# Attention and cross-attention bias adds moved from TensorE rank-1 matmuls to GpSimd and VectorE, and one expert step reordered

A Trainium2 kernel in raw Bass, reviewed for correctness before it was run.

## The reference

~~~python
import numpy as np
import jax
import jax.numpy as jnp
def _softmax(x, axis=-1):
    return jax.nn.softmax(x, axis=axis)
def _gelu(x):
    return jax.nn.gelu(x, approximate=True)
def _silu(x):
    return jax.nn.silu(x)
def _sigmoid(x):
    return jax.nn.sigmoid(x)
def _layernorm(x, axis=-1, eps=1e-05):
    m = jnp.mean(x, axis=axis, keepdims=True)
    v = jnp.var(x, axis=axis, keepdims=True)
    return (x - m) / jnp.sqrt(v + eps)
def _scatter_add(tgt, idx, src, axis=0):
    return tgt.at[idx].add(src)
def _segment_sum(src, seg, n):
    return jax.ops.segment_sum(src, seg, n)
kernel_name = 'mk_decoder_postln_d1_seqx_r8_c9b5de'
def setup_inputs(seed: int=0):
    np.random.seed(seed)
    _w = jnp.asarray
    def _rec_inputs():
        import jax
        import jax.numpy as jnp
        _rk = jax.random.key(seed)
        x = -0.0002928 + 1 * jax.random.normal(jax.random.fold_in(_rk, 1), (2, 512, 128), jnp.float32)
        _lenS = 512 - jax.random.randint(jax.random.fold_in(_rk, 7), (2,), 0, max(1, 512 // 4) + 1, jnp.int32)
        _lenS2 = 32 - jax.random.randint(jax.random.fold_in(_rk, 8), (2,), 0, max(1, 32 // 4) + 1, jnp.int32)
        _ctx_1024P = jax.random.normal(jax.random.fold_in(_rk, 11), (2, 16, 128), jnp.float32)
        _ctx_1024c = jax.random.dirichlet(jax.random.fold_in(_rk, 511), 0.3 * jnp.ones((16,), jnp.float32), (2, 32))
        _ctx_1024t = jnp.einsum('bsk,bkd->bsd', _ctx_1024c, _ctx_1024P)
        _ctx_1024t = _ctx_1024t * jax.lax.rsqrt(jnp.mean(jnp.square(_ctx_1024t)) + 1e-12) * 0.953939
        ctx_1024 = 0.00222621 + 0.99962 * (_ctx_1024t + 0.3 * jax.random.normal(jax.random.fold_in(_rk, 611), (2, 32, 128), jnp.float32))
        return (x, ctx_1024)
    x, ctx_1024 = _rec_inputs()
    def _L0_attn_setup():
        import jax, jax.numpy as jnp
        import numpy as np
        B, S, E, H, P = (2, 256, 128, 16, 256)
        HD = E // H
        key = jax.random.key(seed)
        ks = jax.random.split(key, 10)
        std = E ** (-0.5)
        x = jax.random.normal(ks[0], (B, S, E), jnp.float32)
        Wq = jax.random.normal(ks[1], (E, E), jnp.float32) * std
        Wk = jax.random.normal(ks[2], (E, E), jnp.float32) * std
        Wv = jax.random.normal(ks[3], (E, E), jnp.float32) * std
        Wo = jax.random.normal(ks[4], (E, E), jnp.float32) * std
        rel_key = jax.random.normal(ks[5], (P, HD), jnp.float32) * 0.02
        z = jnp.zeros((E,), jnp.float32)
        return {'x': x, 'Wq': Wq, 'bq': z, 'Wk': Wk, 'bk': z, 'Wv': Wv, 'bv': z, 'Wo': Wo, 'bo': z, 'rel_key': rel_key}
    _L0_attn_all = _L0_attn_setup()
    _L0_attn_in = {k: v for k, v in _L0_attn_all.items() if k in ('Wq', 'bq', 'Wk', 'bk', 'Wv', 'bv', 'Wo', 'bo', 'rel_key')}
    del _L0_attn_all
    def _L0_xattn_setup():
        import jax, jax.numpy as jnp
        import numpy as np
        DIM = 128
        HEADS = 16
        DIM_HEAD = 64
        INNER = HEADS * DIM_HEAD
        EPS = 1e-05
        def _split_heads(t):
            b, n, _ = t.shape
            return t.reshape(b, n, HEADS, DIM_HEAD).transpose(0, 2, 1, 3)
        key = jax.random.key(seed)
        ks = jax.random.split(key, 9)
        b, n, m = (2, 256, 32)
        s = DIM ** (-0.5)
        return {'x': jax.random.normal(ks[0], (b, n, DIM), jnp.float32), 'memories': jax.random.normal(ks[1], (b, m, DIM), jnp.float32), 'ln_g': jnp.ones((DIM,), jnp.float32), 'ln_b': jnp.zeros((DIM,), jnp.float32), 'Wq': jax.random.normal(ks[2], (DIM, INNER), jnp.float32) * s, 'Wkv': jax.random.normal(ks[3], (DIM, 2 * INNER), jnp.float32) * s, 'Wm': jax.random.normal(ks[4], (DIM, INNER), jnp.float32) * s, 'Wo': jax.random.normal(ks[5], (INNER, DIM), jnp.float32) * s, 'bo': jnp.zeros((DIM,), jnp.float32)}
    _L0_xattn_all = _L0_xattn_setup()
    _L0_xattn_in = {k: v for k, v in _L0_xattn_all.items() if k in ('ln_g', 'ln_b', 'Wq', 'Wkv', 'Wm', 'Wo', 'bo')}
    del _L0_xattn_all
    def _L0_ffn_setup():
        import jax, jax.numpy as jnp
        import numpy as np
        H = 128
        E = 8
        B, S = (4, 256)
        key = jax.random.key(seed)
        k1, k2, k3, k4 = jax.random.split(key, 4)
        x = jax.random.normal(k1, (B, S, H), dtype=jnp.float32)
        wg = jax.random.normal(k2, (H, E), dtype=jnp.float32) * 0.02
        W = jax.random.normal(k3, (E, H, H), dtype=jnp.float32) * 0.02
        b = jax.random.normal(k4, (E, H), dtype=jnp.float32) * 0.02
        return {'x': x, 'wg': wg, 'W': W, 'b': b}
    _L0_ffn_all = _L0_ffn_setup()
    _L0_ffn_in = {k: v for k, v in _L0_ffn_all.items() if k in ('wg', 'W', 'b')}
    del _L0_ffn_all
    return {'x': x, 'ctx_1024': ctx_1024, 'L0_attn_Wq': _L0_attn_in['Wq'], 'L0_attn_bq': _L0_attn_in['bq'], 'L0_attn_Wk': _L0_attn_in['Wk'], 'L0_attn_bk': _L0_attn_in['bk'], 'L0_attn_Wv': _L0_attn_in['Wv'], 'L0_attn_bv': _L0_attn_in['bv'], 'L0_attn_Wo': _L0_attn_in['Wo'], 'L0_attn_bo': _L0_attn_in['bo'], 'L0_attn_rel_key': _L0_attn_in['rel_key'], 'L0_xattn_ln_g': _L0_xattn_in['ln_g'], 'L0_xattn_ln_b': _L0_xattn_in['ln_b'], 'L0_xattn_Wq': _L0_xattn_in['Wq'], 'L0_xattn_Wkv': _L0_xattn_in['Wkv'], 'L0_xattn_Wm': _L0_xattn_in['Wm'], 'L0_xattn_Wo': _L0_xattn_in['Wo'], 'L0_xattn_bo': _L0_xattn_in['bo'], 'L0_ffn_wg': _L0_ffn_in['wg'], 'L0_ffn_W': _L0_ffn_in['W'], 'L0_ffn_b': _L0_ffn_in['b']}
def reference(x, ctx_1024, L0_attn_Wq, L0_attn_bq, L0_attn_Wk, L0_attn_bk, L0_attn_Wv, L0_attn_bv, L0_attn_Wo, L0_attn_bo, L0_attn_rel_key, L0_xattn_ln_g, L0_xattn_ln_b, L0_xattn_Wq, L0_xattn_Wkv, L0_xattn_Wm, L0_xattn_Wo, L0_xattn_bo, L0_ffn_wg, L0_ffn_W, L0_ffn_b):
    import jax
    import jax.numpy as jnp
    def _L0_attn_ref(x, Wq, bq, Wk, bk, Wv, bv, Wo, bo, rel_key):
        import jax, jax.numpy as jnp
        import numpy as np
        B, S, E, H, P = (2, 256, 128, 16, 256)
        HD = E // H
        b, s, e = x.shape
        p, hd = rel_key.shape
        h = e // hd
        scale = hd ** (-0.5)
        def split_heads(t):
            return t.reshape(b, s, h, hd).transpose(0, 2, 1, 3)
        q = split_heads(x @ Wq + bq)
        k = split_heads(x @ Wk + bk)
        v = split_heads(x @ Wv + bv)
        scores = jnp.einsum('bhid,bhjd->bhij', q, k)
        rel = jnp.einsum('bhid,pd->bhip', q, rel_key)
        i = jnp.arange(s)[:, None]
        j = jnp.arange(s)[None, :]
        rel_idx = jnp.clip(j - i + p - 1, 0, p - 1)
        bias = jnp.take_along_axis(rel, jnp.broadcast_to(rel_idx[None, None], (b, h, s, s)), axis=3)
        causal = j <= i
        logits = jnp.where(causal[None, None], (scores + bias) * scale, -jnp.inf)
        attn = jax.nn.softmax(logits, axis=-1)
        out = jnp.einsum('bhij,bhjd->bhid', attn, v)
        out = out.transpose(0, 2, 1, 3).reshape(b, s, e)
        return out @ Wo + bo
    def _L0_xattn_ref(x, memories, ln_g, ln_b, Wq, Wkv, Wm, Wo, bo):
        import jax, jax.numpy as jnp
        import numpy as np
        DIM = 128
        HEADS = 16
        DIM_HEAD = 64
        INNER = HEADS * DIM_HEAD
        EPS = 1e-05
        def _split_heads(t):
            b, n, _ = t.shape
            return t.reshape(b, n, HEADS, DIM_HEAD).transpose(0, 2, 1, 3)
        mu = jnp.mean(x, axis=-1, keepdims=True)
        var = jnp.mean(jnp.square(x - mu), axis=-1, keepdims=True)
        xn = (x - mu) * jax.lax.rsqrt(var + EPS) * ln_g + ln_b
        q = _split_heads(xn @ Wq)
        kv = xn @ Wkv
        k = _split_heads(kv[..., :INNER])
        v = _split_heads(kv[..., INNER:])
        mem = _split_heads(memories @ Wm)
        k = jnp.concatenate([k, mem], axis=2)
        v = jnp.concatenate([v, mem], axis=2)
        scale = DIM_HEAD ** (-0.5)
        dots = jnp.einsum('bhid,bhjd->bhij', q, k) * scale
        attn = jax.nn.softmax(dots, axis=-1)
        out = jnp.einsum('bhij,bhjd->bhid', attn, v)
        b, h, n, d = out.shape
        out = out.transpose(0, 2, 1, 3).reshape(b, n, h * d)
        return out @ Wo + bo
    def _L0_ffn_ref(x, wg, W, b):
        import jax, jax.numpy as jnp
        import numpy as np
        H = 128
        E = 8
        B, S = (4, 256)
        Bb, Ss, Hh = x.shape
        Ee = wg.shape[1]
        T = Bb * Ss
        C = T // Ee
        xt = x.reshape(T, Hh)
        logits = xt @ wg
        probs = jax.nn.softmax(logits, axis=-1)
        idx = jnp.argmax(probs, axis=-1)
        mask = jax.nn.one_hot(idx, Ee, dtype=xt.dtype)
        locations = jnp.cumsum(mask, axis=0) - mask
        mask = mask * (locations < C).astype(xt.dtype)
        gate = jnp.sum(probs * mask, axis=-1)
        loc_s = jnp.sum(locations * mask, axis=-1).astype(jnp.int32)
        loc_oh = jax.nn.one_hot(loc_s, C, dtype=xt.dtype)
        dispatch = mask[:, :, None] * loc_oh[:, None, :]
        combine = gate[:, None, None] * dispatch
        exp_in = jnp.einsum('tec,th->ech', dispatch, xt)
        exp_out = jnp.einsum('ech,efh->ecf', exp_in, W) + b[:, None, :]
        out = jnp.einsum('tec,ecf->tf', combine, exp_out)
        return out.reshape(Bb, Ss, Hh)
    x = _layernorm(x + _L0_attn_ref(x, L0_attn_Wq, L0_attn_bq, L0_attn_Wk, L0_attn_bk, L0_attn_Wv, L0_attn_bv, L0_attn_Wo, L0_attn_bo, L0_attn_rel_key), axis=-1)
    x = _layernorm(x + _L0_xattn_ref(x, ctx_1024, L0_xattn_ln_g, L0_xattn_ln_b, L0_xattn_Wq, L0_xattn_Wkv, L0_xattn_Wm, L0_xattn_Wo, L0_xattn_bo), axis=-1)
    x = _layernorm(x + _L0_ffn_ref(x, L0_ffn_wg, L0_ffn_W, L0_ffn_b), axis=-1)
    return x
_drawn_inputs = setup_inputs
def setup_inputs(seed=0):
    import zlib
    import numpy as np
    out = dict(_drawn_inputs(seed))
    spreads = {'L0_attn_bq': (0.0, 0.303),
     'L0_attn_bk': (0.0, 0.8),
     'L0_attn_bv': (0.0, 0.1),
     'L0_attn_bo': (0.0, 0.1),
     'L0_xattn_ln_g': (1.0, 0.2),
     'L0_xattn_ln_b': (0.0, 0.1),
     'L0_xattn_bo': (0.0, 0.1)}
    factors = {'L0_attn_rel_key': 8.0, 'L0_ffn_b': 8.0}
    for name, (base, spread) in spreads.items():
        noise = np.random.default_rng([zlib.crc32(name.encode()), seed]).standard_normal(out[name].shape)
        drawn = base * np.exp(spread * noise) if base else spread * noise
        out[name] = jnp.asarray(drawn.astype(out[name].dtype))
    for name, factor in factors.items():
        out[name] = (out[name] * factor).astype(out[name].dtype)
    return out
~~~

## The kernel before

This version passed the check below.

Parts that the change does not touch are left out, as marked.

~~~python
from contextlib import ExitStack
import concourse.bass as bass
from concourse import mybir
from concourse.alu_op_type import AluOpType as ALU
F32 = mybir.dt.float32
F32R = mybir.dt.float32r
BF16 = mybir.dt.bfloat16
ACT = mybir.ActivationFunctionType
AX = mybir.AxisListType
P = 128
NB, S, E = 2, 512, 128
T = S // P
EPS = 1e-5
NEG = -1e30
H, HD, REL = 16, 8, 256
QI = P // H
GI = 32
GT = GI // QI
G = S // GI
WIN = S - QI
TW = WIN + GI
SCALE_A = HD ** -0.5
def chunks(g):
    return -(-GI * (g + 1) // P)
TR0 = [sum(chunks(k) for k in range(g)) for g in range(G + 1)]
NTR = TR0[G]
assert NTR % 4 == 0
XD, M = 64, 32
NP = 8
KEYS = S + M
KH = KEYS // 2
NU = NP * T
SCALE_B = XD ** -0.5
NE, CAP = 8, NB * S // 8
EXPERT_BANKS = (2, 0, 6)
X2T_BANKS = (0, 5)
TT = NB * T
PREP_1 = (1, 3, 5, 7)
SETUP = (9, 11, 13)
WO_0, LN_0, APPLY_0, LN_1, APPLY_1, XN_0 = 17, 18, 20, 21, 23, 24
PIECES_0 = (25, 26, 27, 28)
LNS = ((0, "attention"), (0, "inner"), (1, "attention"), (1, "inner"), (0, "memories"), (1, "memories"))
LN_MORE = 2 * T + 1
LN_BEGIN, LN = 2 * T + 1, 3 * T + 1
N_LOADS_A, N_LOADS_B = 6, 9
OWN = (slice(0, XD), slice(XD, 2 * XD))
OTHER = OWN[::-1]
TOKENS = (slice(0, S), slice(M, KEYS))
MEMORIES = (slice(S, KEYS), slice(0, M))
MEM, Q, K, V = range(4)
Q_REP_PARTS = ((0, slice(0, P)), (0, slice(P, S)), (1, slice(0, S)))
A_PJ, V_PJ, G_PJ = 7, 10, 2
A_Q, A_K = 3, 6
V_MEM = 6
def decoder_layer(nc, x, ctx, wq, bq, wk, bk, wv, bv, wo, bo, rel, ln_g, ln_b, xwq, xwkv, xwm, xwo, xbo,
                  wg, we, be, out):
    with ExitStack() as stack:
        def sb(name, shape, dt=F32):
            return stack.enter_context(nc.sbuf_tensor(name, shape, dt))
        def sem(name):
            return stack.enter_context(nc.semaphore(name))
        ident = sb("ident", [P, P])
        ones_row = sb("ones_row", [1, P])
        ones_bf = sb("ones_bf", [P, P], BF16)
        before = sb("before", [P, P], BF16)
        head_mask = sb("head_mask", [P, H])
        quad_mask = sb("quad_mask", [P, 4])
        power = sb("power", [P, TT])
        rank = sb("rank", [P, NE])
        wqkv = sb("wqkv", [P, 3, E])
        wo_sb = sb("wo_sb", [P, E])
        bcols = sb("bcols", [P, 6])
        rel0_row = sb("rel0_row", [1, H, HD])
        rows = sb("rows", [1, 3, E])
        rel_sb = sb("rel_sb", [P, REL // P, HD])
        rel_ext = sb("rel_ext", [HD, TW + QI])
        minus_rel0 = sb("minus_rel0", [HD, 1])
        toep = sb("toep", [P, TW])
        xwo_sb = sb("xwo_sb", [P, NP, E])
        ctx_sb = sb("ctx_sb", [NB * M, E])
        ctxT = sb("ctxT", [P, NB * M])
        wg_sb = sb("wg_sb", [P, NE])
        we_sb = sb("we_sb", [P, NE, E])
        weT = sb("weT", [P, NE, E])
        be_sb = sb("be_sb", [NE, E])
        x_sb = [sb(f"x_sb{b}", [P, T, E]) for b in range(NB)]
        xT = sb("xT", [P, S])
        qT = [sb(f"qT{b}", [P, S]) for b in range(NB)]
        kT = [sb(f"kT{b}", [P, S]) for b in range(NB)]
        v_sb = [sb(f"v_sb{b}", [P, T, E]) for b in range(NB)]
        q_rep = sb("q_rep", [NB * QI * HD, H, S])
        q_heads = [sb(f"q_heads{k}", [P, GI, H]) for k in range(2)]
# ... lines 93 to 117 left out
        probTm = sb("probTm", [2 * M, P])
        outT_b = sb("outT_b", [P, NP, S])
        x2T = sb("x2T", [P, TT * P])
        lg = sb("lg", [P, TT, NE])
# ... lines 122 to 130 left out
        q_scratch = nc.dram_tensor("q_scratch", (NB, P, S), F32, kind="Internal").ap()
        bank = stack.enter_context(nc.psum_tensor("bank", [P, 8, 512], F32))
        ld_x, ld_q, ld_rel, ld_a, ld_b = [sem("ld_x0"), sem("ld_x1")], sem("ld_q"), sem("ld_rel"), sem("ld_a"), sem("ld_b")
        ld_pair = [sem("ld_pair0"), sem("ld_pair1")]
        sc_w, sc_r = [[sem(f"{name}{n}") for n in range(len(Q_REP_PARTS))] for name in ("scratch_written", "q_rep_loaded")]
        g_const, v_set, v_bias, pe_set, a_set = sem("g_const"), sem("v_set"), sem("v_bias"), sem("pe_set"), sem("a_set")
        ld_toep = sem("toeplitz_loaded")
        pe_prep, v_prep, a_prep = sem("pe_prep"), sem("v_prep"), sem("a_prep")
        g_build = sem("g_build")
        pe_sa, v_maxa, a_expa, v_rca, v_na = sem("pe_scores_a"), sem("v_max_a"), sem("a_exp_a"), sem("v_recip_a"), sem("v_norm_a")
        pe_tra, v_eva, a_eva, pe_pva, v_oa = sem("pe_transposed_a"), sem("v_evac_a"), sem("a_evac_a"), sem("pe_pv_a"), sem("v_out_a")
        pe_wo, v_za, v_zb, v_ln, g_pow = sem("pe_wo"), sem("v_resid_a"), sem("v_resid_b"), sem("v_ln"), sem("g_pow")
        pe_xn, a_xn = sem("pe_xn"), sem("a_xn")
        pe_pj, a_pj, v_pj, g_pj = sem("pe_proj"), sem("a_proj"), sem("v_proj"), sem("g_proj")
        pe_sb, v_maxb, a_expb, v_rcb, v_nb, g_nb = sem("pe_scores_b"), sem("v_max_b"), sem("a_exp_b"), sem("v_recip_b"), sem("v_norm_b"), sem("g_norm_b")
        pe_trb, v_evb, v_evm, a_evb, pe_pvb, a_ob = sem("pe_transposed_b"), sem("v_evac_b"), sem("v_evac_mem"), sem("a_evac_b"), sem("pe_pv_b"), sem("a_out_b")
        pe_wob = sem("pe_wo_b")
        pe_m, v_m, a_m = sem("pe_moe"), sem("v_moe"), sem("a_moe")
        pe_y, v_gate, v_acc, v_fin, v_lnf = sem("pe_expert"), sem("v_gate"), sem("v_acc"), sem("v_finish"), sem("v_stats_final")
        v_lnm, a_part, g_sum = sem("v_ln_final"), sem("a_part"), sem("g_sum")
        g_powf, st_out = sem("g_pow_final"), sem("stored")
        x_rows = x.rearrange("b (t p) e -> b p t e", p=P)
        out_rows = out.rearrange("b (t p) e -> p (b t) e", p=P)
        passed = {name: sem(f"passed_{name}") for name in ("pool", "pe", "dve")}
        def stand_alone(eng, name):
            eng.sem_inc(passed[name])
        block = stack.enter_context(nc.Block())
        @block.sync
        def _(sp):
            sp.dma_start(x_sb[0][:], x_rows[0]).then_inc(ld_x[0], 16)
            sp.dma_start(wqkv[:, 0, :], wq).then_inc(ld_q, 16)
            sp.dma_start(bcols[:, 0:1], bq.rearrange("(p a) -> p a", a=1)).then_inc(ld_q, 16)
            sp.dma_start(wqkv[:, 1, :], wk).then_inc(ld_a, 16)
            sp.dma_start(wqkv[:, 2, :], wv).then_inc(ld_a, 16)
            sp.dma_start(bcols[:, 1:2], bk.rearrange("(p a) -> p a", a=1)).then_inc(ld_a, 16)
            sp.dma_start(rel0_row[:], rel[0:1, :].unsqueeze(1).broadcast_to([1, H, HD])).then_inc(ld_a, 16)
            sp.dma_start(rows[:, 0, :], bv.rearrange("(a n) -> a n", a=1)).then_inc(ld_a, 16)
            sp.dma_start(rows[:, 1, :], bo.rearrange("(a n) -> a n", a=1)).then_inc(ld_a, 16)
            for b in range(NB):
                sp.wait_ge(a_prep, b + 1)
                for n, (row, part) in enumerate(Q_REP_PARTS):
                    if row == b:
                        sp.dma_start(q_scratch[b, :, part], qT[b][:, part]).then_inc(sc_w[n], 16)
                for n, (row, part) in enumerate(Q_REP_PARTS):
                    if row == b:
                        sp.wait_ge(sc_w[n], 16)
                        for i in range(b * QI, (b + 1) * QI):
                            sp.dma_start(q_rep[HD * i:HD * (i + 1), :, part],
                                         q_scratch[b, :, part].rearrange("(h d) i -> d h i", d=HD)).then_inc(sc_r[n], 16)
                if b == 0:
                    sp.dma_start(x_sb[1][:], x_rows[1]).then_inc(ld_x[1], 16)
                    sp.dma_start(wo_sb[:], wo).then_inc(ld_b, 16)
                    sp.dma_start(xwo_sb[:], xwo.rearrange("(c p) n -> p c n", p=P)).then_inc(ld_b, 16)
                    sp.dma_start(rows[:, 2, :], xbo.rearrange("(a n) -> a n", a=1)).then_inc(ld_b, 16)
                    sp.dma_start(bcols[:, 2:3], ln_g.rearrange("(p a) -> p a", a=1)).then_inc(ld_b, 16)
                    sp.dma_start(bcols[:, 3:4], ln_b.rearrange("(p a) -> p a", a=1)).then_inc(ld_b, 16)
                    sp.dma_start(ctx_sb[:], ctx.rearrange("b m e -> (b m) e")).then_inc(ld_b, 16)
                    sp.dma_start(wg_sb[:], wg).then_inc(ld_b, 16)
                    sp.dma_start(we_sb[:], we.rearrange("e f h -> f e h")).then_inc(ld_b, 16)
                    sp.dma_start(be_sb[:], be).then_inc(ld_b, 16)
            def load_pair(p, k):
                for j, src in enumerate((xwq[:, bass.ds(p * P, P)], xwkv[:, bass.ds(p * P, P)],
                                         xwkv[:, bass.ds(p * P + NP * P, P)], xwm[:, bass.ds(p * P, P)])):
                    sp.dma_start(w_pair[k][:, j, :], src).then_inc(ld_pair[k], 16)
            load_pair(0, 0)
            load_pair(1, 1)
            for b in range(NB):
                with sp.Fori(1 - b, NP // 2) as r:
                    for k in range(2):
                        sp.wait_ge(pe_pj, r * 8 + (b * 4 * NP + 4 * (k - 1)))
                        load_pair(r * 2 + k, k)
            for n in range(NB):
                sp.wait_ge(v_lnm, LN_MORE * (n + 1))
                sp.dma_start(out_rows[:, T * n:T * (n + 1), :], y_out[:, T * n:T * (n + 1), :]).then_inc(st_out, 16)
            sp.wait_ge(st_out, 16 * NB)
        @block.gpsimd
        def _(pool):
# ... lines 208 to 218 left out
            for k in range(2):
                pool.memset(q_pos[k][:], 0.0).then_inc(g_const, 1)
            pool.memset(ones_row[:], 1.0).then_inc(g_const, 1)
            for k in range(2):
                masked(q_pos[k][:].rearrange("p (t i) h -> p t i h", i=QI), -QI * HD, 1,
# ... lines 224 to 227 left out
            masked(before[:], -1, -1, [[1, P]], ALU.is_ge, 0.0, 15)
            pool.iota(rank[:], [[-1, NE]], base=NE, channel_multiplier=0, allow_small_or_imprecise_dtypes=True).then_inc(g_const, 1)
            def build(gg):
                k, b, g = gg % 2, gg // G, gg % G
# ... lines 232 to 245 left out
                rep = q_rep[part, :, GI * g:GI * (g + 1)].rearrange("p h (t i) -> p t i h", i=QI)
                pick = head_mask[part, QI * b:QI * (b + 1)].unsqueeze(1).unsqueeze(3).broadcast_to([n, GT, QI, H])
                pool.tensor_tensor(q_pos[k][0:n].rearrange("p (t i) h -> p t i h", i=QI), rep, pick,
                                   ALU.mult).then_inc(g_build, 1)
                if b > 0:
                    pool.wait_ge(g_build, 2 * gg + 2)
            def rsqrt(n):
                pool.wait_ge(v_ln, LN * n + LN_BEGIN)
                pool.tensor_tensor(rstd[:, 0:T], var_eps[:, 0:T], power[:, 0:T], ALU.pow).then_inc(g_pow, 1)
                pool.wait_ge(g_pow, n + 1)
            def normalise(u, i):
                pool.wait_ge(v_rcb, u * 2 + 1)
                stand_alone(pool, "pool")
                row = prob_b[i][:, 0, :]
                pool.tensor_scalar(row, row, stat_b[:, 2, 0:1], 1.0, ALU.mult,
                                   ALU.mult).then_inc(g_nb, 1)
            for gg in range(NB * G):
                if gg == LN_0 + 3:
                    rsqrt(0)
                if gg == LN_1 + 3:
                    rsqrt(1)
                build(gg)
            def split_q(pg, k):
                pool.wait_ge(a_pj, pg * A_PJ + A_Q)
                for h in range(2):
                    if h == 1:
                        pool.wait_ge(g_pj, pg * G_PJ + 1)
# ... lines 273 to 278 left out
                if slot != NB * NU - 1:
                    normalise(u + 1, 1 - it % 2)
                if it == 1 and (slot is None or slot < NB * NU - T):
                    pool.wait_ge(g_nb, u + 2)
                    split_q(pg + 1, 1 - k)
                if slot in (0, 1):
                    rsqrt(2 + slot)
                if slot == NU:
                    rsqrt(4)
            split_q(0, 0)
            normalise(0, 0)
            for b in range(NB):
                for it in range(T):
                    unit(b * NP, 0, it, b * NU + it)
                with pool.Fori(0, NP // 2 - 1) as r:
                    for k in (1, 0):
                        for it in range(T):
                            unit(r * 2 + (b * NP + 2 - k), k, it)
                for it in range(T):
                    unit(b * NP + NP - 1, 1, it, b * NU + NU - T + it)
            rsqrt(5)
            for t in range(TT):
                part = parts[t % 3]
                pool.wait_ge(a_part, 4 * (t + 1))
                pool.tensor_tensor(part[:, 0:2, :], part[:, 0:2, :], part[:, 2:4, :], ALU.add).then_inc(g_sum, 1)
                pool.wait_ge(g_sum, 2 * t + 1)
                pool.tensor_tensor(part[:, 0, :], part[:, 0, :], part[:, 1, :], ALU.add).then_inc(g_sum, 1)
                if t == 5 or t == TT - 1:
                    b = int(t == TT - 1)
# ... lines 308 to 311 left out
        def _(act):
# ... lines 313 to 325 left out
            def prep_q(b, n):
                act.wait_ge(pe_prep, 4 * b + 2)
                act.activation(qT[b][:], bank[:, n, :], ACT.Identity, bias=bcols[:, 4:5],
                               scale=SCALE_A).then_inc(a_prep, 1)
# ... lines 330 to 366 left out
            for gg in range(NB * G):
# ... lines 368 to 376 left out
                if gg == XN_0:
                    act.wait_ge(ld_b, 16 * N_LOADS_B)
                    xn_evac(0)
                if gg in PIECES_0[Q:]:
# ... lines 381 to 433 left out
            act.wait_ge(pe_m, 6)
            for b in range(NB):
                copy(coefT[:, b * S:(b + 1) * S], bank[0:NE, 4 + b, :], a_m)
            for t in range(1, TT):
                scaled_parts(t)
        @block.tensor
        def _(pe):
            def transpose_to(out, in_, k=P):
                return pe.transpose(out, in_, ident[0:k, 0:k])
            def add_bias(n, row):
                return pe.matmul(bank[:, n, :], ones_row[:], rows[:, row, :].unsqueeze(1).broadcast_to([1, T, E]),
                                 start=False, stop=True, skip_group_check=True)
            pe.wait_ge(ld_rel, 16)
            pe.wait_ge(g_const, 2)
            for c in range(REL // P):
                last = transpose_to(bank[0:HD, 0, c * P:(c + 1) * P], rel_sb[:, c, :])
            last.then_inc(pe_set, 1)
            def setup(n):
                if n == 0:
                    pe.wait_ge(ld_b, 16 * N_LOADS_B)
                    pe.wait_ge(v_prep, 6)
                else:
                    pe.wait_ge(a_set, n + 4)
# ... lines 457 to 462 left out
            def prep_x(b):
                pe.wait_ge(ld_x[b], 16)
                for t in range(T):
                    last = transpose_to(bank[:, 7, t * P:(t + 1) * P], x_sb[b][:, t, :])
                last.then_inc(pe_prep, 1)
            def prep(b, j, n):
                if j < 2:
                    pe.matmul(bank[:, n, :], wqkv[:, j, :], xT[:], start=True, stop=True).then_inc(pe_prep, 1)
                else:
                    for t in range(T):
                        pe.matmul(bank[:, n, t * E:(t + 1) * E], xT[:, t * P:(t + 1) * P], wqkv[:, 2, :],
                                  start=(t == 0), stop=False, skip_group_check=True)
                    add_bias(n, 0).then_inc(pe_prep, 1)
            def scores_a(gg, t):
                b, g = gg // G, gg % G
                if t == 0:
                    pe.wait_ge(g_build, 2 * (gg + 1))
                if g == 0 and t == 0:
                    pe.wait_ge(v_prep, b * 3 + 2)
                if gg == 0 and t == 0:
                    pe.wait_ge(ld_toep, 16 * QI)
                if gg > 0:
                    pe.wait_ge(a_expa, GT * (gg - 1) + t + 1)
                n = GI * (g + 1)
                q0 = GI * g + QI * t
                tile = slice(QI * t, QI * (t + 1))
                near = max(0, q0 - REL)
                if near:
                    pe.matmul(bank[:, t, 0:near], q_heads[gg % 2][:, tile, :], kT[b][:, 0:near], start=True, stop=True)
                pe.matmul(bank[:, t, near:n], q_heads[gg % 2][:, tile, :], kT[b][:, near:n], start=True, stop=False)
                pe.matmul(bank[:, t, near:n], q_pos[gg % 2][:, tile, :], toep[:, WIN - q0 + near:WIN - q0 + n],
                          start=False, stop=True).then_inc(pe_sa, 1)
            def evacuated(n):
                pe.wait_ge((v_eva, a_eva)[n % 2], n // 2 + 1)
            def transposes_a(gg, c):
# ... lines 498 to 501 left out
                if gg == 0 and c == 0:
                    pe.wait_ge(a_prep, 1)
                    pe.wait_ge(v_prep, 3)
                if n >= 2:
                    evacuated(n - 2)
# ... lines 507 to 511 left out
            def pv_a(gg, c):
# ... lines 513 to 516 left out
                if gg == G and c == 0:
                    pe.wait_ge(v_prep, 6)
                rows_n = min(P, GI * (g + 1) - P * c)
                for q in range(4):
                    moving = probT_a[0:rows_n, c, :].rearrange("p (i h) -> p i h", h=H)[:, :, 4 * q:4 * q + 4]
                    last = pe.matmul(bank[32 * q:32 * q + 32, 6, 0:P], v_sb[b][0:rows_n, c, 32 * q:32 * q + 32],
                                     moving, start=(c == 0), stop=(c == chunks(g) - 1),
                                     tile_position=(0, 32 * q))
                if c == chunks(g) - 1:
                    last.then_inc(pe_pva, 1)
            def wo_a(b):
                pe.wait_ge(v_oa, 2 * G * (b + 1))
                for t in range(T):
                    pe.matmul(bank[:, 7, t * E:(t + 1) * E], outT_a[b][:, t * P:(t + 1) * P], wo_sb[:],
                              start=(t == 0), stop=False, skip_group_check=True)
                add_bias(7, 1).then_inc(pe_wo, 1)
            def xn_transposes(b):
                pe.wait_ge(v_ln, LN * (2 * b + 2))
                for t in range(T):
                    last = transpose_to(bank[:, 7, t * P:(t + 1) * P], x1n[:, t, :])
                last.then_inc(pe_xn, 1)
            def piece(pg, k, row, j, n=7, tiles=range(T)):
                first = isinstance(pg, int) and pg == 0
                if j == MEM:
                    memories = ctxT[:, row * M:(row + 1) * M]
                    pe.wait_ge(ld_pair[k], pg * 32 + (2 - k) * 32)
                    pe.matmul(bank[:, n, 2 * P:2 * P + M], w_pair[k][:, 3, :], memories, start=True, stop=True)
                    pe.matmul(bank[0:M, n, 3 * P:4 * P], memories, w_pair[k][:, 3, :], start=True,
                              stop=True).then_inc(pe_pj, 1)
                if j == Q:
                    if not first:
                        pe.wait_ge(a_pj, pg * A_PJ)
                    pe.matmul(bank[:, n, :], w_pair[k][:, 0, :], xnT[row][:], start=True, stop=True).then_inc(pe_pj, 1)
                if j == K:
                    pe.wait_ge(a_pj, pg * A_PJ + A_Q)
                    pe.matmul(bank[:, n, :], w_pair[k][:, 1, :], xnT[row][:], start=True, stop=True).then_inc(pe_pj, 1)
                if j == V:
                    if tiles[0] == 0:
# ... lines 555 to 571 left out
            prep_x(0)
            pe.wait_ge(v_prep, 1)
            pe.wait_ge(ld_q, 2 * 16)
            prep(0, 0, 4)
            pe.wait_ge(ld_a, 16 * N_LOADS_A)
            pe.wait_ge(g_const, 10)
            pe.matmul(bank[:, 1, 0:1], rel0_row[:].rearrange("a h d -> a (h d)"), ones_row[:, 0:1], start=True, stop=True)
# ... lines 579 to 583 left out
            for gg in range(NB * G):
                if gg == PREP_1[0]:
                    prep_x(1)
                if gg == PREP_1[1]:
                    pe.wait_ge(v_prep, 4)
                    prep(1, 0, 7)
                if gg == PREP_1[2]:
                    pe.wait_ge(a_prep, 2)
                    prep(1, 1, 7)
                if gg == PREP_1[3]:
                    pe.wait_ge(v_prep, 5)
                    prep(1, 2, 7)
                if gg in SETUP:
# ... lines 597 to 624 left out
            pv_a(NB * G - 1, chunks(G - 1) - 1)
            def wo_b(pairs, tiles):
                for p in pairs:
                    for t in tiles:
                        pe.matmul(bank[:, 7, t * E:(t + 1) * E], outT_b[:, p, t * P:(t + 1) * P],
                                  xwo_sb[:, p, :], start=(p == 0 and t == 0), stop=False, skip_group_check=True)
            def unit(pg, k, row, it, slot=None):
# ... lines 632 to 638 left out
                for h in range(2):
# ... lines 640 to 649 left out
                    if h == 1 and it == 0 and (slot is None or slot < NB * NU - T):
                        piece(pg + 1, 1 - k, (slot + T) // NU if slot is not None else row, MEM, 6)
                    if h == 1:
                        last = transpose_to(bank[0:2 * M, 6, P:2 * P], prob_b[it % 2][:].rearrange("p h n -> p (h n)")[:, S:S + 2 * M])
                    last.then_inc(pe_trb, 1)
                    if slot == 0 and h == 0:
                        pe.wait_ge(a_pj, A_PJ)
                        wo_a(1)
                    if slot == NU and h == 0:
                        pe.wait_ge(a_pj, (NP + 1) * A_PJ)
                        pe.wait_ge(a_ob, NU)
                        wo_b(range(NP), range(T))
                        add_bias(7, 2).then_inc(pe_wob, 1)
                next_scores(1)
                if slot == 0:
                    pe.wait_ge(v_za, 2)
                if slot == NU:
                    pe.wait_ge(v_zb, 1)
                if slot is None or slot < NB * NU - T:
                    piece(pg + 1, 1 - k, (slot + T) // NU if slot is not None else row, (Q, K, V, V)[it],
                          tiles=range(2 * it - 4, 2 * it - 2) if it > 1 else ())
                else:
                    if it == 0:
                        pe.wait_ge(a_pj, NB * NP * A_PJ)
                        pe.wait_ge(a_ob, u)
                    wo_b(range(NP - 1), (it, ))
                pe.wait_ge(v_evb, u + 1)
                pe.wait_ge(v_evm, u + 1)
# ... lines 678 to 683 left out
                for c in range(T):
                    for h in range(2):
                        last = pe.matmul(bank[OWN[h], 6, 0:P], v_pair[k][:, c, OWN[h]], probT_b[h][:, c, :],
                                         start=False, stop=(c == T - 1), tile_position=(0, XD * h), skip_group_check=True)
                last.then_inc(pe_pvb, 1)
                if slot == 3:
# ... lines 690 to 692 left out
            for b in range(NB):
                for it in range(T):
                    unit(b * NP, 0, b, it, b * NU + it)
                with pe.Fori(0, NP // 2 - 1) as r:
                    for k in (1, 0):
                        for it in range(T):
                            unit(r * 2 + (b * NP + 2 - k), k, b, it)
                for it in range(T):
                    unit(b * NP + NP - 1, 1, b, it, b * NU + NU - T + it)
            pe.wait_ge(a_ob, NB * NU)
            wo_b((NP - 1, ), range(T))
            add_bias(7, 2).then_inc(pe_wob, 1)
            def experts(t):
                if t >= 3:
                    pe.wait_ge(v_acc, 4 * (t - 2))
                    pe.wait_ge(a_part, 4 * (t - 2))
                for c in range(2):
                    last = pe.matmul(bank[:, EXPERT_BANKS[t % 3] + c, :], x2T[:, t * P:(t + 1) * P],
                                     weT[:, 4 * c:4 * c + 4, :].rearrange("p e f -> p (e f)"), start=True, stop=True)
                last.then_inc(pe_y, 1)
            for b in range(NB):
                pe.wait_ge(v_ln, (len(LNS) - 1 + b) * LN)
                for t in range(T):
                    last = transpose_to(bank[:, X2T_BANKS[b], t * P:(t + 1) * P], x2[:, b * T + t, :])
                last.then_inc(pe_m, 1)
                pe.wait_ge(a_m, b + 1)
                for t in range(b * T, (b + 1) * T):
                    last = pe.matmul(bank[:, 4, t * NE:(t + 1) * NE], x2T[:, t * P:(t + 1) * P], wg_sb[:],
                                     start=True, stop=True)
                last.then_inc(pe_m, 1)
                experts(b)
            pe.wait_ge(v_m, 8)
            pe.wait_ge(g_const, 17)
            for t in range(TT - 1):
                pe.matmul(bank[:, 5, (t + 1) * NE:TT * NE], ones_bf[:],
                          chosen_bf[:, t:t + 1, :].broadcast_to([P, TT - 1 - t, NE]),
                          start=(t == 0), stop=False, skip_group_check=True)
            pe.matmul(bank[:, 5, 0:TT * NE], before[:], chosen_bf[:].rearrange("p t e -> p (t e)"),
                      start=False, stop=True, skip_group_check=True).then_inc(pe_m, 1)
            pe.wait_ge(v_zb, NB)
            experts(2)
            pe.wait_ge(v_m, 10)
            for t in range(TT):
                last = transpose_to(bank[0:NE, 4 + t // 4, (t % 4) * P:(t % 4 + 1) * P], coef[:, t, :])
            last.then_inc(pe_m, 1)
            pe.wait_ge(a_m, 5)
            for t in range(TT):
                last = pe.matmul(bank[:, 4 + t // 4, (t % 4) * P:(t % 4 + 1) * P], coefT[:, t * P:(t + 1) * P],
                                 be_sb[:], start=True, stop=True)
            last.then_inc(pe_m, 1)
            for t in range(3, TT):
                experts(t)
        @block.vector
        def _(dve):
            dve.wait_ge(ld_q, 2 * 16)
            dve.tensor_scalar(bcols[:, 4:5], bcols[:, 0:1], SCALE_A, None, ALU.mult).then_inc(v_set, 1)
            dve.wait_ge(g_const, 5)
            dve.tensor_reduce(quad_mask[:], head_mask[:].rearrange("p (c q) -> p q c", q=4), AX.X,
                              ALU.add).then_inc(v_set, 1)
            def prep_x(b):
                dve.wait_ge(pe_prep, b * 4 + 1)
                dve.tensor_copy(xT[:], bank[:, 7, :]).then_inc(v_prep, 1)
            def prep_k(b, n):
                dve.wait_ge(pe_prep, b * 4 + 3)
                if b == 0:
                    dve.tensor_tensor(bcols[:, 5:6], bank[:, 1, 0:1], bcols[:, 1:2], ALU.add).then_inc(v_bias, 1)
                    dve.wait_ge(v_bias, 1)
                dve.tensor_scalar(kT[b][:], bank[:, n, :], bcols[:, 5:6], None, ALU.add).then_inc(v_prep, 1)
            def prep_v(b, n):
                dve.wait_ge(pe_prep, b * 4 + 4)
                dve.tensor_copy(v_sb[b][:], bank[:, n, :].rearrange("p (t e) -> p t e", e=E)).then_inc(v_prep, 1)
            def max_a(gg, t):
                dve.wait_ge(pe_sa, GT * gg + t + 1)
                dve.tensor_reduce(stat_a[:, 0, gg % 2, t:t + 1], bank[:, t, 0:GI * (gg % G + 1)], AX.X, ALU.max,
                                  negate=True).then_inc(v_maxa, 1)
            def normalise_a(gg, t):
                dve.wait_ge(a_expa, GT * gg + t + 1)
                dve.reciprocal(stat_a[:, 2, gg % 2, t:t + 1], stat_a[:, 1, gg % 2, t:t + 1]).then_inc(v_rca, 1)
                dve.wait_ge(v_rca, GT * gg + t + 1)
                row = prob_a[gg % 2][:, t, 0:GI * (gg % G + 1)]
                dve.tensor_scalar(row, row, stat_a[:, 2, gg % 2, t:t + 1], None, ALU.mult).then_inc(v_na, 1)
            def ln_begin(i, src):
                v0 = LN * i
                for t in range(T):
                    dve.bn_stats(stats[:, t, :], src[:, t, :]).then_inc(v_ln, 1)
                for t in range(T):
                    dve.wait_ge(v_ln, v0 + t + 1)
                    dve.bn_aggr(moments[:, t, :], stats[:, t, :]).then_inc(v_ln, 1)
                dve.wait_ge(v_ln, v0 + 2 * T)
                dve.tensor_scalar(var_eps[:, 0:T], moments[:, 0:T, 1], EPS, None, ALU.add).then_inc(v_ln, 1)
            def ln_apply(i, src, out):
                dve.wait_ge(g_pow, i + 1)
                for t in range(T):
                    dve.tensor_scalar(out[:, t, :], src[:, t, :], moments[:, t, 0:1], rstd[:, t:t + 1],
                                      ALU.subtract, ALU.mult).then_inc(v_ln, 1)
                dve.wait_ge(v_ln, LN * (i + 1))
            def row_tiles(tile, b):
                return tile[:, b * T:(b + 1) * T, :]
            def residual_a(b):
                dve.wait_ge(pe_wo, b + 1)
                dve.tensor_tensor(row_tiles(z, b), bank[:, 7, :].rearrange("p (t e) -> p t e", e=E), x_sb[b][:],
                                  ALU.add).then_inc(v_za, 1)
                dve.wait_ge(v_za, b + 1)
            def residual_b(b):
                dve.wait_ge(pe_wob, b + 1)
                dve.tensor_tensor(row_tiles(z, b), bank[:, 7, :].rearrange("p (t e) -> p t e", e=E), x1[b][:],
                                  ALU.add).then_inc(v_zb, 1)
                dve.wait_ge(v_zb, b + 1)
            def piece(pg, k, j, n=7):
                if j == MEM:
                    dve.wait_ge(pe_pj, pg * 4 + 1)
                    for h in range(2):
                        dve.tensor_copy(k_split[k][OWN[h], h, MEMORIES[h]], bank[OWN[h], n, 2 * P:2 * P + M]).then_inc(v_pj, 1)
                    for h in range(2):
# ... lines 807 to 822 left out
            def max_b(u, h):
                dve.wait_ge(pe_sb, u * 2 + (h + 1))
                dve.tensor_reduce(stat_b[:, 0, h:h + 1], bank[:, 2 * h:2 * h + 2, 0:KH], AX.XY, ALU.max,
                                  negate=True).then_inc(v_maxb, 1)
            def recip_b(u, h, i):
                dve.wait_ge(a_expb, u * 2 + (h + 1))
# ... lines 829 to 833 left out
            def take_out(gg):
                b, g = gg // G, gg % G
                dve.wait_ge(pe_pva, gg + 1)
                dve.tensor_tensor(o_masked[:], bank[:, 6, 0:P].rearrange("p (i q) -> p i q", q=4),
                                  quad_mask[:].unsqueeze(1).broadcast_to([P, GI, 4]), ALU.mult).then_inc(v_oa, 1)
                dve.wait_ge(v_oa, 2 * gg + 1)
                dve.tensor_reduce(outT_a[b][:, GI * g:GI * (g + 1)], o_masked[:], AX.X, ALU.add).then_inc(v_oa, 1)
            prep_x(0)
            prep_k(0, 5)
# ... lines 843 to 958 left out
            step(dve.tensor_copy(chosen_bf[:], chosen[:]), 8)
            dve.tensor_reduce(tok[:, 2, :], ex[:], AX.X, ALU.add).then_inc(v_gate, 1)
            dve.wait_ge(v_gate, 1)
            dve.reciprocal(tok[:, 2, :], tok[:, 2, :]).then_inc(v_gate, 1)
# ... lines 963 to 970 left out
            def accumulate(t, e):
# ... lines 972 to 976 left out
                dve.scalar_tensor_tensor(out=z[:, t, :], in0=y, scalar=coef[:, t, e:e + 1],
                                         in1=(z if e else x2)[:, t, :], op0=ALU.mult,
                                         op1=ALU.add).then_inc(v_acc, 1)
            def finish(t, n):
                if n == 0:
                    dve.wait_ge(g_sum, 2 * (t + 1))
                    dve.wait_ge(v_acc, 4 * (t + 1))
                    dve.tensor_tensor(z[:, t, :], z[:, t, :], parts[t % 3][:, 0, :], ALU.add).then_inc(v_fin, 1)
                if n == 1:
                    dve.wait_ge(pe_m, 7)
                    dve.wait_ge(v_fin, 2 * t + 1)
                    dve.tensor_tensor(z[:, t, :], bank[:, 4 + t // 4, (t % 4) * P:(t % 4 + 1) * P], z[:, t, :],
                                      ALU.add).then_inc(v_fin, 1)
                if n == 2:
                    dve.wait_ge(v_fin, 2 * t + 2)
                    dve.bn_stats(stats[:, t, :], z[:, t, :]).then_inc(v_lnf, 1)
            def last_ln_begin(b):
# ... lines 994 to 997 left out
                dve.tensor_scalar(var_eps[:, b * T:(b + 1) * T], moments[:, b * T:(b + 1) * T, 1], EPS, None,
                                  ALU.add).then_inc(v_lnm, 1)
            def last_ln_apply(b):
                dve.wait_ge(g_powf, b + 1)
# ... lines 1002 to 1016 left out
_INS = ['x', 'ctx_1024', 'L0_attn_Wq', 'L0_attn_bq', 'L0_attn_Wk', 'L0_attn_bk', 'L0_attn_Wv', 'L0_attn_bv',
        'L0_attn_Wo', 'L0_attn_bo', 'L0_attn_rel_key', 'L0_xattn_ln_g', 'L0_xattn_ln_b', 'L0_xattn_Wq',
        'L0_xattn_Wkv', 'L0_xattn_Wm', 'L0_xattn_Wo', 'L0_xattn_bo', 'L0_ffn_wg', 'L0_ffn_W', 'L0_ffn_b']
def kernel(**inputs):
# ... lines 1021 to 1025 left out
    for name in _INS:
        a = np.ascontiguousarray(inputs[name])
        arrays[f"in_{name}"] = a
        args.append(nc.dram_tensor(f"in_{name}", a.shape, mybir.dt.from_np(a.dtype), kind="ExternalInput").ap())
    out = nc.dram_tensor("out_x", (NB, S, E), F32, kind="ExternalOutput").ap()
# ... lines 1031 to 1033 left out
~~~

## The change

The change takes most of the ones-times-bias matmuls off TensorE. The biases are loaded broadcast over 128 partitions: VectorE adds `bv` while it evacuates V, and GpSimd folds `bo` into `x_sb` and, for batch 0, `xbo` into `x1[0]` ahead of the residual adds. Batch 1's `xbo` stays a matmul at the tail. `experts(3)` is also issued before the wait on the coefficient copies, so that TensorE has work during that wait.

~~~diff
--- before.py
+++ after.py
@@ -35,15 +35,16 @@
 EXPERT_BANKS = (2, 0, 6)
 X2T_BANKS = (0, 5)
 TT = NB * T
 PREP_1 = (1, 3, 5, 7)
+X_PLUS_BO = (10, 14)
 SETUP = (9, 11, 13)
 WO_0, LN_0, APPLY_0, LN_1, APPLY_1, XN_0 = 17, 18, 20, 21, 23, 24
 PIECES_0 = (25, 26, 27, 28)
 LNS = ((0, "attention"), (0, "inner"), (1, "attention"), (1, "inner"), (0, "memories"), (1, "memories"))
 LN_MORE = 2 * T + 1
 LN_BEGIN, LN = 2 * T + 1, 3 * T + 1
-N_LOADS_A, N_LOADS_B = 6, 9
+N_LOADS_A, N_LOADS_B = 5, 11
 OWN = (slice(0, XD), slice(XD, 2 * XD))
 OTHER = OWN[::-1]
 TOKENS = (slice(0, S), slice(M, KEYS))
 MEMORIES = (slice(S, KEYS), slice(0, M))
@@ -70,9 +71,10 @@
         wqkv = sb("wqkv", [P, 3, E])
         wo_sb = sb("wo_sb", [P, E])
         bcols = sb("bcols", [P, 6])
         rel0_row = sb("rel0_row", [1, H, HD])
-        rows = sb("rows", [1, 3, E])
+        bias_rows = sb("bias_rows", [P, 3, E])
+        xbo_row = sb("xbo_row", [1, E])
         rel_sb = sb("rel_sb", [P, REL // P, HD])
         rel_ext = sb("rel_ext", [HD, TW + QI])
         minus_rel0 = sb("minus_rel0", [HD, 1])
         toep = sb("toep", [P, TW])
@@ -136,8 +138,9 @@
         g_const, v_set, v_bias, pe_set, a_set = sem("g_const"), sem("v_set"), sem("v_bias"), sem("pe_set"), sem("a_set")
         ld_toep = sem("toeplitz_loaded")
         pe_prep, v_prep, a_prep = sem("pe_prep"), sem("v_prep"), sem("a_prep")
         g_build = sem("g_build")
+        g_bias = sem("g_bias")
         pe_sa, v_maxa, a_expa, v_rca, v_na = sem("pe_scores_a"), sem("v_max_a"), sem("a_exp_a"), sem("v_recip_a"), sem("v_norm_a")
         pe_tra, v_eva, a_eva, pe_pva, v_oa = sem("pe_transposed_a"), sem("v_evac_a"), sem("a_evac_a"), sem("pe_pv_a"), sem("v_out_a")
         pe_wo, v_za, v_zb, v_ln, g_pow = sem("pe_wo"), sem("v_resid_a"), sem("v_resid_b"), sem("v_ln"), sem("g_pow")
         pe_xn, a_xn = sem("pe_xn"), sem("a_xn")
@@ -163,10 +166,9 @@
             sp.dma_start(wqkv[:, 1, :], wk).then_inc(ld_a, 16)
             sp.dma_start(wqkv[:, 2, :], wv).then_inc(ld_a, 16)
             sp.dma_start(bcols[:, 1:2], bk.rearrange("(p a) -> p a", a=1)).then_inc(ld_a, 16)
             sp.dma_start(rel0_row[:], rel[0:1, :].unsqueeze(1).broadcast_to([1, H, HD])).then_inc(ld_a, 16)
-            sp.dma_start(rows[:, 0, :], bv.rearrange("(a n) -> a n", a=1)).then_inc(ld_a, 16)
-            sp.dma_start(rows[:, 1, :], bo.rearrange("(a n) -> a n", a=1)).then_inc(ld_a, 16)
+            sp.dma_start(bias_rows[:, 0, :], bv.rearrange("(a n) -> a n", a=1).broadcast_to([P, E])).then_inc(ld_a, 16)
             for b in range(NB):
                 sp.wait_ge(a_prep, b + 1)
                 for n, (row, part) in enumerate(Q_REP_PARTS):
                     if row == b:
@@ -180,9 +182,12 @@
                 if b == 0:
                     sp.dma_start(x_sb[1][:], x_rows[1]).then_inc(ld_x[1], 16)
                     sp.dma_start(wo_sb[:], wo).then_inc(ld_b, 16)
                     sp.dma_start(xwo_sb[:], xwo.rearrange("(c p) n -> p c n", p=P)).then_inc(ld_b, 16)
-                    sp.dma_start(rows[:, 2, :], xbo.rearrange("(a n) -> a n", a=1)).then_inc(ld_b, 16)
+                    sp.dma_start(xbo_row[:], xbo.rearrange("(a n) -> a n", a=1)).then_inc(ld_b, 16)
+                    for n, row in ((1, bo), (2, xbo)):
+                        sp.dma_start(bias_rows[:, n, :],
+                                     row.rearrange("(a n) -> a n", a=1).broadcast_to([P, E])).then_inc(ld_b, 16)
                     sp.dma_start(bcols[:, 2:3], ln_g.rearrange("(p a) -> p a", a=1)).then_inc(ld_b, 16)
                     sp.dma_start(bcols[:, 3:4], ln_b.rearrange("(p a) -> p a", a=1)).then_inc(ld_b, 16)
                     sp.dma_start(ctx_sb[:], ctx.rearrange("b m e -> (b m) e")).then_inc(ld_b, 16)
                     sp.dma_start(wg_sb[:], wg).then_inc(ld_b, 16)
@@ -258,9 +263,17 @@
                 stand_alone(pool, "pool")
                 row = prob_b[i][:, 0, :]
                 pool.tensor_scalar(row, row, stat_b[:, 2, 0:1], 1.0, ALU.mult,
                                    ALU.mult).then_inc(g_nb, 1)
+            def add_bias(tile, n):
+                pool.tensor_tensor(tile[:], tile[:], bias_rows[:, n:n + 1, :].broadcast_to([P, T, E]),
+                                   ALU.add).then_inc(g_bias, 1)
             for gg in range(NB * G):
+                if gg in X_PLUS_BO:
+                    b = X_PLUS_BO.index(gg)
+                    pool.wait_ge(pe_prep, 4 * b + 1)
+                    pool.wait_ge(ld_b, 16 * N_LOADS_B)
+                    add_bias(x_sb[b], 1)
                 if gg == LN_0 + 3:
                     rsqrt(0)
                 if gg == LN_1 + 3:
                     rsqrt(1)
@@ -284,8 +297,11 @@
                 if slot in (0, 1):
                     rsqrt(2 + slot)
                 if slot == NU:
                     rsqrt(4)
+            pool.wait_ge(v_ln, 2 * LN)
+            add_bias(x1[0], 2)
+            pool.wait_ge(g_bias, 3)
             split_q(0, 0)
             normalise(0, 0)
             for b in range(NB):
                 for it in range(T):
@@ -439,10 +455,10 @@
         @block.tensor
         def _(pe):
             def transpose_to(out, in_, k=P):
                 return pe.transpose(out, in_, ident[0:k, 0:k])
-            def add_bias(n, row):
-                return pe.matmul(bank[:, n, :], ones_row[:], rows[:, row, :].unsqueeze(1).broadcast_to([1, T, E]),
+            def add_xbo(n):
+                return pe.matmul(bank[:, n, :], ones_row[:], xbo_row[:].unsqueeze(1).broadcast_to([1, T, E]),
                                  start=False, stop=True, skip_group_check=True)
             pe.wait_ge(ld_rel, 16)
             pe.wait_ge(g_const, 2)
             for c in range(REL // P):
@@ -469,11 +485,11 @@
                 if j < 2:
                     pe.matmul(bank[:, n, :], wqkv[:, j, :], xT[:], start=True, stop=True).then_inc(pe_prep, 1)
                 else:
                     for t in range(T):
-                        pe.matmul(bank[:, n, t * E:(t + 1) * E], xT[:, t * P:(t + 1) * P], wqkv[:, 2, :],
-                                  start=(t == 0), stop=False, skip_group_check=True)
-                    add_bias(n, 0).then_inc(pe_prep, 1)
+                        last = pe.matmul(bank[:, n, t * E:(t + 1) * E], xT[:, t * P:(t + 1) * P], wqkv[:, 2, :],
+                                         start=True, stop=True)
+                    last.then_inc(pe_prep, 1)
             def scores_a(gg, t):
                 b, g = gg // G, gg % G
                 if t == 0:
                     pe.wait_ge(g_build, 2 * (gg + 1))
@@ -526,11 +542,11 @@
                     last.then_inc(pe_pva, 1)
             def wo_a(b):
                 pe.wait_ge(v_oa, 2 * G * (b + 1))
                 for t in range(T):
-                    pe.matmul(bank[:, 7, t * E:(t + 1) * E], outT_a[b][:, t * P:(t + 1) * P], wo_sb[:],
-                              start=(t == 0), stop=False, skip_group_check=True)
-                add_bias(7, 1).then_inc(pe_wo, 1)
+                    last = pe.matmul(bank[:, 7, t * E:(t + 1) * E], outT_a[b][:, t * P:(t + 1) * P], wo_sb[:],
+                                     start=True, stop=True)
+                last.then_inc(pe_wo, 1)
             def xn_transposes(b):
                 pe.wait_ge(v_ln, LN * (2 * b + 2))
                 for t in range(T):
                     last = transpose_to(bank[:, 7, t * P:(t + 1) * P], x1n[:, t, :])
@@ -657,10 +673,13 @@
                         wo_a(1)
                     if slot == NU and h == 0:
                         pe.wait_ge(a_pj, (NP + 1) * A_PJ)
                         pe.wait_ge(a_ob, NU)
-                        wo_b(range(NP), range(T))
-                        add_bias(7, 2).then_inc(pe_wob, 1)
+                        for t in range(T):
+                            for p in range(NP):
+                                last = pe.matmul(bank[:, 7, t * E:(t + 1) * E], outT_b[:, p, t * P:(t + 1) * P],
+                                                 xwo_sb[:, p, :], start=(p == 0), stop=(p == NP - 1))
+                        last.then_inc(pe_wob, 1)
                 next_scores(1)
                 if slot == 0:
                     pe.wait_ge(v_za, 2)
                 if slot == NU:
@@ -700,9 +719,9 @@
                 for it in range(T):
                     unit(b * NP + NP - 1, 1, b, it, b * NU + NU - T + it)
             pe.wait_ge(a_ob, NB * NU)
             wo_b((NP - 1, ), range(T))
-            add_bias(7, 2).then_inc(pe_wob, 1)
+            add_xbo(7).then_inc(pe_wob, 1)
             def experts(t):
                 if t >= 3:
                     pe.wait_ge(v_acc, 4 * (t - 2))
                     pe.wait_ge(a_part, 4 * (t - 2))
@@ -734,14 +753,15 @@
             pe.wait_ge(v_m, 10)
             for t in range(TT):
                 last = transpose_to(bank[0:NE, 4 + t // 4, (t % 4) * P:(t % 4 + 1) * P], coef[:, t, :])
             last.then_inc(pe_m, 1)
+            experts(3)
             pe.wait_ge(a_m, 5)
             for t in range(TT):
                 last = pe.matmul(bank[:, 4 + t // 4, (t % 4) * P:(t % 4 + 1) * P], coefT[:, t * P:(t + 1) * P],
                                  be_sb[:], start=True, stop=True)
             last.then_inc(pe_m, 1)
-            for t in range(3, TT):
+            for t in range(4, TT):
                 experts(t)
         @block.vector
         def _(dve):
             dve.wait_ge(ld_q, 2 * 16)
@@ -754,14 +774,16 @@
                 dve.tensor_copy(xT[:], bank[:, 7, :]).then_inc(v_prep, 1)
             def prep_k(b, n):
                 dve.wait_ge(pe_prep, b * 4 + 3)
                 if b == 0:
+                    dve.wait_ge(ld_a, 16 * N_LOADS_A)
                     dve.tensor_tensor(bcols[:, 5:6], bank[:, 1, 0:1], bcols[:, 1:2], ALU.add).then_inc(v_bias, 1)
                     dve.wait_ge(v_bias, 1)
                 dve.tensor_scalar(kT[b][:], bank[:, n, :], bcols[:, 5:6], None, ALU.add).then_inc(v_prep, 1)
             def prep_v(b, n):
                 dve.wait_ge(pe_prep, b * 4 + 4)
-                dve.tensor_copy(v_sb[b][:], bank[:, n, :].rearrange("p (t e) -> p t e", e=E)).then_inc(v_prep, 1)
+                dve.tensor_tensor(v_sb[b][:], bank[:, n, :].rearrange("p (t e) -> p t e", e=E),
+                                  bias_rows[:, 0:1, :].broadcast_to([P, T, E]), ALU.add).then_inc(v_prep, 1)
             def max_a(gg, t):
                 dve.wait_ge(pe_sa, GT * gg + t + 1)
                 dve.tensor_reduce(stat_a[:, 0, gg % 2, t:t + 1], bank[:, t, 0:GI * (gg % G + 1)], AX.X, ALU.max,
                                   negate=True).then_inc(v_maxa, 1)
@@ -788,13 +810,16 @@
                 dve.wait_ge(v_ln, LN * (i + 1))
             def row_tiles(tile, b):
                 return tile[:, b * T:(b + 1) * T, :]
             def residual_a(b):
+                dve.wait_ge(g_bias, b + 1)
                 dve.wait_ge(pe_wo, b + 1)
                 dve.tensor_tensor(row_tiles(z, b), bank[:, 7, :].rearrange("p (t e) -> p t e", e=E), x_sb[b][:],
                                   ALU.add).then_inc(v_za, 1)
                 dve.wait_ge(v_za, b + 1)
             def residual_b(b):
+                if b == 0:
+                    dve.wait_ge(g_bias, 3)
                 dve.wait_ge(pe_wob, b + 1)
                 dve.tensor_tensor(row_tiles(z, b), bank[:, 7, :].rearrange("p (t e) -> p t e", e=E), x1[b][:],
                                   ALU.add).then_inc(v_zb, 1)
                 dve.wait_ge(v_zb, b + 1)
~~~

## The check

The check is the build for the chip, then a run in the instruction-level simulator with its race detector on. The run must end, and the outputs must be finite and agree with the reference within bounds. The ways it can end:

A. it passes
B. a data race: two accesses to the same memory (SBUF, PSUM or DRAM) that nothing orders, a PSUM bank conflict among them
C. a semaphore race: a wait that different increments can meet, or an increment or clear that is not ordered with a wait and can change what the wait sees
D. deadlock or hang: instructions wait on each other for ever, whether the build finds the cycle, the simulator stops, or the run times out
E. NaN or inf turns up in an output or on the way
F. wrong values: finite, but they differ from the reference by more than the check allows
G. a read of memory that was never written or still holds another tile's data, or an access out of bounds
H. the build refuses the kernel: no space, an operand or instruction that the hardware rules do not allow, or a check of the builder such as low-precision accumulation
I. the chip stops the program with an error

## The review, before the run

**Load counts.** `ld_a` now covers wk, wv, bk, rel0 and the bv rows, five loads against `N_LOADS_A = 5`. `ld_b` covers wo, xwo, xbo_row, two bias rows, ln_g, ln_b, ctx, wg, we and be, eleven against 11. Every visible wait takes the full total, so partial DMA completions cannot satisfy one.

**`bias_rows[:, 0]`.** VectorE reads it in `prep_v`. The new `dve.wait_ge(ld_a, 16 * N_LOADS_A)` in `prep_k(0)` precedes that on the same engine. The add has one PSUM input and one SBUF input, which is allowed.

**`x_sb[b]`, written in place by GpSimd.**
- Its earlier reader is `prep_x(b)` on TensorE. `pe_prep` rises four times per batch, so `4 * b + 1` gives 1 and 5, each the last transpose of that batch.
- TensorE waited for `ld_x[b]` before those transposes, so the DMA write is ordered transitively. The old `residual_a` already relied on this kind of chain.
- Its later reader is `residual_a(b)`, behind `g_bias >= b + 1`. GpSimd raises `g_bias` at gg=10, gg=14 and after the loop, so 1, 2 and 3 match the three adds in order. One engine makes all the increments.
- The adds work partition by partition, so no Q7 core reads another core's output.

**No hang from the new GpSimd waits.** At gg=14, `pe_prep >= 5` needs `prep_x(1)`, which TensorE runs at gg=1. The `ld_b` loads depend on SP and `a_prep`, not on later GpSimd work. `residual_a(0)` comes at about gg=17, after GpSimd's add at gg=10.

**`x1[0]`.**
- GpSimd waits for `v_ln >= 2 * LN`, which is 26. Each norm makes 4+4+1+4=13 increments, so the batch-0 attention norm has written `x1[0]` and the inner norm has finished reading it. The inner norm therefore sees x1 without xbo, as the reference requires.
- VectorE reaches that count at gg=23. Its last GpSimd input is `rsqrt(1)` at GpSimd's gg=24, before the new wait.
- `residual_b(0)` waits for `g_bias` 3. Batch 1 still gets xbo through `add_xbo(7)`, so each bias is added once.

**PSUM groups.** The V and `wo_a` tiles are now single matmuls with start and stop. The slot==NU output loop has t outside and p inside, so each tile finishes all eight pairs before the next `start` clears the bank's written bits. The Trainium skill's PSUM page says a start clears bits but not data, so finished columns survive. The batch-1 path still interleaves tiles, but keeps its single start and final `start=False`.

**`experts(3)` moved.**
- It writes banks 2 and 3, last used by tile 0, and waits for `v_acc >= 4` and `a_part >= 4`.
- ScalarE's visible loop after `act.wait_ge(pe_m, 6)` starts at t=1, so `scaled_parts(0)` comes earlier. `pe_m` 6 is also signalled before `experts(3)`.
- VectorE needs `pe_m` 7 only in `finish(t, 1)`. `finish(0, 0)` requires `v_acc >= 4`, so tile 0's accumulation does not depend on the delayed matmuls. No cycle forms.
- Banks 4 and 5 are not touched, and the `a_m >= 5` wait still guards their reuse. `x2T` tile 3 was covered by `a_m >= 1`.

**Space and build.** `rows` on one partition already reserved its width on all 128, so the net growth is 512 bytes per partition for `xbo_row`. One semaphore is added. The broadcast operands resemble those already used in `build`.

**Numerics.** Only fp32 association changes. Expert choice by argmax is discontinuous, but perturbations near 1e-6 should rarely flip a choice among 1024 tokens.

The place deserving the least trust is the in-place update of `x_sb` and `x1[0]`. A reader in the omitted lines would see biased data or race. All visible readers are ordered, and the visible uses of the old row buffer and bias helper are replaced.

Chances: A 90%, B 3%, C 1%, D 2%, E 0.5%, F 2%, G 0.5%, H 1%, I 0%.

Forecast: A.

## The result

The version passed the check.

## Why

The pass covers the whole kernel. The reasons below come from reading the shown code, and no run with a part left out is shown.

**In-place add on `x_sb`.** GpSimd must write after TensorE's transposes and before `residual_a`. `pool.wait_ge(pe_prep, 4 * b + 1)` gives the first order. `pe_prep` rises four times per batch (transposes, Q, K, V), so values 1 and 5 are exactly the ends of the two sets of transposes. TensorE waited for `ld_x[b]` before those transposes, so the load is ordered as well. `dve.wait_ge(g_bias, b + 1)` gives the second order. For batch 0 the `ld_b` wait already implies the first order, because SP issues those loads after `a_prep` 1, which follows the Q projection. For batch 1, without the `pe_prep` wait and unless a wait left out of `build` gives the same order, `bo` could reach Q, K and V through `xT`, or the two accesses would race (not run).

**In-place add on `x1[0]`.** `pool.wait_ge(v_ln, 2 * LN)` is 26, the end of the batch-0 inner norm at 13 increments per norm. Waiting only for `LN` would not by itself keep the add behind that norm's apply step, which still reads `x1[0]`; whether waits left out of `build` would do so cannot be seen (not run). `residual_b(0)` waits for `g_bias` 3, the third add in GpSimd's order. The GpSimd wait cannot hang on itself: the last value VectorE needs from GpSimd for norm 1 is `rsqrt(1)`, which stands earlier in GpSimd's code.

**Counts.** There are five loads on `ld_a` and eleven on `ld_b`, as `N_LOADS_A, N_LOADS_B = 5, 11` says. With 6 left in place, a wait for 96 would face only 80 increments and never end. With 9 left in place, a wait for 144 could pass while some of the 176 increments were still to come (both not run).

**PSUM groups.** In the batch-0 output projection, `t` is the outer loop and `start=(p == 0)` opens one tile at a time in bank 7. All eight pairs of a tile finish before the next start clears the bank's bits, and finished data stays. With `p` outside and the same flags, the starts of tiles 1 to 3 would clear the bits of open tiles, and the next pair would overwrite their partial sums or a group check would object (not run). The batch-1 path interleaves tiles, and it keeps a single start at `p == 0 and t == 0`, with `add_xbo` closing it.

**Each bias once.** `bv` goes into V at evacuation, `bo` into both `x_sb` tiles, and `xbo` into `x1[0]` for batch 0 and through `add_xbo(7)` for batch 1. `x1[1]` gets no GpSimd add.

**`experts(3)` ahead of `a_m` 5.** It writes banks 2 and 3 and waits for `v_acc` 4 and `a_part` 4, both belonging to tile 0. `pe_m` 6 is signalled before it. On VectorE the shown wait for `pe_m` 7 is in `finish(t, 1)`, which needs `v_fin` from `finish(t, 0)`, which in turn needs tile 0's accumulation. So nothing it waits for sits behind `pe_m` 7. Moving `experts(4)` up as well would ask for `v_acc` 8. Whether that closes a cycle depends on the order of `accumulate` and `finish` in lines left out.

The evidence does not settle the margin of the numeric comparison, whether any token's expert choice was close, or what the left-out lines of ScalarE and VectorE do in detail. It also shows no time, so the gain is open.

## On a chip

The pass shows no chip timing. The Trainium skill's GPSIMD page puts two-input elementwise work there at about half VectorE's speed, so whether the moved adds stay hidden has to be measured. Agreement on the chip is also not shown, and the argmax choice of expert makes small fp32 differences worth checking there.

## The review in hindsight

The forecast was right. The deciding step was to place each in-place add between its last old reader and its first new reader with numbers: `pe_prep` 1 and 5, `v_ln` 26, and `g_bias` 1, 2 and 3. The `experts(3)` paragraph also mattered. It checked that "`finish(0, 0)` requires `v_acc >= 4`", so tile 0's accumulation precedes the wait for `pe_m` 7.

One point can be added. The review is right that "The new `dve.wait_ge(ld_a, 16 * N_LOADS_A)` in `prep_k(0)`" orders the `bias_rows` load. The count of `pe_prep` already does so too: its third increment comes from TensorE's K projection, after TensorE's own wait on `ld_a`, and VectorE waits for 3 there. The added wait is harmless and appears redundant. The distrust placed on readers in left-out lines was fair, and the pass answers it.

## What to carry to other kernels

When a bias is folded into a tensor in place, list every reader of the unbiased value, and check that the write is ordered after all of them, on every engine, and that every reader of the biased value is ordered after the write. Recount load totals whenever a DMA is added, removed or moved to another semaphore: a total that is too high hangs, and one that is too low can let a read pass early. When the closing matmul of a shared PSUM bank is removed, check that each tile's accumulation finishes before the next start in that bank and 32-partition quadrant. When work is moved ahead of a wait, follow its own waits and confirm that none depends on a signal that now comes after it.
